# A change to a kernel

A Trainium2 kernel in Tile for eight cores. Each change is traced through the code before it is run; then its result is given, and at the end why.

## The inputs

From the reference program:

~~~python
kernel_name = 'mk_adj_preln_d2_adj_r2_6ce142'
_drawn_inputs = setup_float32
def setup_float32(seed: int=0):
    np.random.seed(seed)
    _w = jnp.asarray
    def _rec_inputs():
        import jax
        import jax.numpy as jnp
        _gk = jax.random.key(0)
        x = -0.0002928 + 1 * jax.random.normal(jax.random.fold_in(_gk, 1), (4096, 256), jnp.float32)
        _w = (1.0 + jnp.arange(4096, dtype=jnp.float32)) ** (-0.5)
        _w = _w / _w.mean()
        _pij = jnp.clip(0.000488281 * _w[:, None] * _w[None, :], 0.0, 1.0)
        _a = jax.random.uniform(jax.random.fold_in(_gk, 2), (4096, 4096)) < _pij
        _af = _a.astype(jnp.float32)
        adj = _af
        return (x, adj)
    x, adj = _rec_inputs()
    def _L0_gnn_setup():
        import jax, jax.numpy as jnp
        import numpy as np
        N = 4096
        D_IN = 256
        HEADS = 8
        DPH = 256 // HEADS
        EDGE_P = 0.01
        key = jax.random.key(0)
        k1, k2, k3 = jax.random.split(key, 3)
        H = jax.random.normal(k1, (N, D_IN), dtype=jnp.float32)
        adj = (jax.random.uniform(k2, (N, N)) < EDGE_P).astype(jnp.float32)
        limit = float(np.sqrt(6.0 / (D_IN + DPH)))
        W = jax.random.uniform(k3, (HEADS, D_IN, DPH), jnp.float32, -limit, limit)
        b = jnp.zeros((HEADS, DPH), jnp.float32)
        return {'H': H, 'adj': adj, 'W': W, 'b': b}
    _L0_gnn_all = _L0_gnn_setup()
    _L0_gnn_in = {k: v for k, v in _L0_gnn_all.items() if k in ('W', 'b')}
    del _L0_gnn_all
    def _L1_gnn_setup():
        import jax, jax.numpy as jnp
        import numpy as np
        N = 4096
        DIN = 256
        DOUT = 256
        key = jax.random.key(0)
        k1, k2, k3 = jax.random.split(key, 3)
        H_in = jax.random.normal(k1, (N, DIN), dtype=jnp.float32)
        u = jax.random.uniform(k2, (N, N), dtype=jnp.float32)
        upper = (u < 0.005).astype(jnp.float32)
        upper = jnp.triu(upper, k=1)
        A = upper + upper.T
        limit = np.sqrt(6.0 / (DIN + DOUT)).astype(np.float32)
        W = jax.random.uniform(k3, (DIN, DOUT), dtype=jnp.float32, minval=-limit, maxval=limit)
        return {'H_in': H_in, 'A': A, 'W': W}
    _L1_gnn_all = _L1_gnn_setup()
    _L1_gnn_in = {k: v for k, v in _L1_gnn_all.items() if k in ('W',)}
    del _L1_gnn_all
    return {'x': x, 'adj': adj, 'L0_gnn_W': _L0_gnn_in['W'], 'L0_gnn_b': _L0_gnn_in['b'], 'L1_gnn_W': _L1_gnn_in['W']}
def setup_float32(seed=0):
    import zlib
    import numpy as np
    out = dict(_drawn_inputs(seed))
    spreads = {'L0_gnn_b': (0.0, 0.1)}
    factors = {}
    for name, (base, spread) in spreads.items():
        noise = np.random.default_rng([zlib.crc32(name.encode()), seed]).standard_normal(out[name].shape)
        drawn = base * np.exp(spread * noise) if base else spread * noise
        out[name] = jnp.asarray(drawn.astype(out[name].dtype))
    for name, factor in factors.items():
        out[name] = (out[name] * factor).astype(out[name].dtype)
    return out
def setup_inputs():
    return {k: jnp.asarray(v).astype(jnp.bfloat16) for k, v in setup_float32(0).items()}
~~~

## The kernel

This version passes the check below.

~~~python
from concourse import bass, mybir
from concourse.libnrt import get_dma_mask_from_physical, logical_to_physical_core_id
from concourse.replica_groups import PhysicalAddress
from concourse.masks import make_identity
AF = mybir.ActivationFunctionType
ALU = mybir.AluOpType
ET = mybir.EngineType
ALL = ("core_a", "core_b", "hbm")
NT = 4
NC = 16
D = 256
HW = 272
def input_shard_spec():
    return {"x": (ALL, None), "adj": (ALL, None)}
def kernel(tc, ins, outs):
    nc = tc.nc
    bf = mybir.dt.bfloat16
    f32 = mybir.dt.float32
    x, adj = ins["x"], ins["adj"]
    W0, b0, W1 = ins["L0_gnn_W"], ins["L0_gnn_b"], ins["L1_gnn_W"]
    out = outs[0]
    groups = [list(range(8))]
    with (
        tc.sbuf_pool(name="sb", bufs=1) as sb,
        tc.sbuf_pool(name="wk", bufs=2) as wk,
        tc.psum_pool(name="tp", bufs=2) as tpp,
        tc.psum_pool(name="mm", bufs=2) as mmp,
        tc.psum_pool(name="l1", bufs=1) as l1p,
    ):
        xo = [sb.tile([128, D], bf, name=f"xo{t}") for t in range(NT)]
        an = [sb.tile([128, 4, 1024], bf, name=f"an{t}") for t in range(NT)]
        H = [sb.tile([128, 8, HW], bf, name=f"H{t}") for t in range(NT)]
        G = [sb.tile([128, 8, D], bf, name=f"G{t}") for t in range(NT)]
        O = [sb.tile([128, 8, D], bf, name=f"O{t}") for t in range(NT)]
        zz = sb.tile([128, D], bf, name="zz")
        adjT = [sb.tile([128, NC, 128], f32, name=f"adjT{t}") for t in range(NT)]
        x1 = [sb.tile([128, D], f32, name=f"x1_{t}") for t in range(NT)]
        xb = [sb.tile([128, D], f32, name=f"xb{t}") for t in range(NT)]
        g = [sb.tile([128, D], bf, name=f"g_{t}") for t in range(NT)]
        dinv = [sb.tile([128, 1], f32, name=f"dinv{t}") for t in range(NT)]
        w0 = sb.tile([128, 2, 8, 32], bf, name="w0")
        w1 = sb.tile([128, 2, D], bf, name="w1")
        bb = sb.tile([128, D], bf, name="bb")
        eps = sb.tile([128, 1], f32, name="eps")
        warm = sb.tile([128, 1], f32, name="warm")
        idb = sb.tile([128, 128], bf, name="idb")
        w0v = w0[:].rearrange("k c h e -> k c (h e)")
        def load_x(t):
            nc.sync.dma_start(out=xo[t][:], in_=x[t * 128 : (t + 1) * 128, :])
        def load_adj(t, q):
            r0 = t * 128 + q * 32
            return nc.sync.dma_start(
                out=an[t][:, q], in_=adj[r0 : r0 + 32, :].rearrange("i (p m) -> p i m", p=4)
            )
        def after(load, done):
            tc.add_manual_dep(
                load.ins,
                done.ins.name,
                mybir.DependencyInfo(mybir.DependencyClass.Sync, mybir.DependencyReason.DATA),
                reason="the broadcast takes the queue first",
            )
        def flip(t, q):
            src = an[t][:, q].bitcast(f32).rearrange("k (b t j c) -> k t c b j", b=2, t=4, j=16)
            nc.vector.transpose(out=adjT[t][:, :, 32 * q : 32 * q + 32], in_=src)
        def lhs(t, s):
            return adjT[t][:, s // 2].bitcast(bf).rearrange("k (n e) -> k n e", e=2)[:, :, s % 2]
        with (
            tc.collective(
                replica_groups=groups,
                shared_outs=[h[:, :, :D] for h in H] + [a[:] for a in G + O],
                sems=13,
            ) as cc,
            tc.manual_schedule(
                engines={ET.PE, ET.DVE, ET.Activation, ET.Pool, ET.SP}
            ),
        ):
            nsem = [0]
            def gather(dst, src, pattern="R (j s) f -> S (R j) s f", sizes={"j": 16}):
                sem = cc.sems[nsem[0]]
                nsem[0] += 1
                inc = cc.remote_dma_broadcast_einops(dst, src, remote_sem=sem, repeat=pattern, sizes=sizes)
                cc.wait_inc(sem, inc, acquire=[dst])
            def collect(dst, o):
                sem = cc.sems[nsem[0]]
                nsem[0] += 1
                for arm in tc.SwitchCoreId([ET.Pool], n=128):
                    rank = arm.logical % 8
                    root = logical_to_physical_core_id(arm.logical - rank, arm.node_id_4)
                    pa = PhysicalAddress.from_phys(root, node_id=arm.node_id_4)
                    cc.remote_dma(
                        dst[:, rank],
                        o[:],
                        remote_sem=sem,
                        pid=pa.pnc,
                        routing_id=pa.rid,
                        dma_engine_mask=get_dma_mask_from_physical(int(arm) % 128, root),
                    )
                    if rank == 0:
                        total = 0
                        for r in range(8):
                            peer = logical_to_physical_core_id(arm.logical + r, arm.node_id_4)
                            total += get_dma_mask_from_physical(peer, root).bit_count()
                        cc.wait_inc(sem, total, acquire=[dst[:]])
            nc.gpsimd.memset(zz[:], 0.0)
            nc.vector.memset(eps[:], 1e-5)
            nc.scalar.activation(out=warm[:], in_=eps[:], func=AF.Abs_reciprocal_sqrt)
            load_x(0)
            load_adj(0, 0)
            load_adj(0, 1)
            load_x(1)
            load_adj(0, 2)
            load_adj(0, 3)
            load_x(2)
            load_x(3)
            for t in range(NT):
                nc.gpsimd.memset(O[t][:], 0.0)
            for t in range(NT):
                nc.gpsimd.memset(H[t][:, :, D : D + 1], 1.0)
            make_identity(nc, idb[:])
            st0 = [sb.tile([128, 6], f32, name=f"st0_{t}") for t in range(NT)]
            mv0 = [sb.tile([128, 2], f32, name=f"mv0_{t}") for t in range(NT)]
            sc0 = [sb.tile([128, 1], f32, name=f"sc0_{t}") for t in range(NT)]
            hc = [sb.tile([128, D], f32, name=f"hc{t}") for t in range(NT)]
            hn = [sb.tile([128, D], bf, name=f"hn{t}") for t in range(NT)]
            def rsqrt(dst, src, bias):
                nc.scalar.activation(out=dst[:], in_=src, func=AF.Abs_reciprocal_sqrt, bias=bias)
            def norm(t):
                nc.vector.bn_stats(out=st0[t][:], in_=xo[t][:])
                nc.vector.bn_aggr(out=mv0[t][:], in_=st0[t][:])
                nc.vector.tensor_scalar(
                    out=hc[t][:], in0=xo[t][:], scalar1=mv0[t][:, 0:1], scalar2=0.0, op0=ALU.subtract, op1=ALU.max
                )
                rsqrt(sc0[t], mv0[t][:, 1:2], eps[:])
                done = nc.vector.tensor_scalar(
                    out=hn[t][:], in0=hc[t][:], scalar1=sc0[t][:], scalar2=None, op0=ALU.mult
                )
                gather(H[t][:, :, :D], hn[t][:])
                return done
            norm(0)
            flip(0, 0)
            flip(0, 1)
            done = norm(1)
            after(load_adj(1, 0), done)
            for q in range(1, 4):
                load_adj(1, q)
            flip(0, 2)
            flip(0, 3)
            norm(2)
            done = norm(3)
            load = nc.sync.dma_start(out=bb[:], in_=b0[:, :].flatten().partition_broadcast(128))
            after(load, done)
            load_adj(2, 0)
            for q in range(1, 4):
                load_adj(2, q)
            for c in range(2):
                nc.sync.dma_start(
                    out=w0[:, c], in_=W0[:, c * 128 : (c + 1) * 128, :].rearrange("h k e -> k h e")
                )
            for q in range(4):
                load_adj(3, q)
            nc.sync.dma_start(out=w1[:], in_=W1[:, :].rearrange("(c k) d -> k c d", c=2))
            for t in range(NT):
                nc.gpsimd.tensor_tensor(out=xb[t][:], in0=xo[t][:], in1=bb[:], op=ALU.add)
            for q in range(4):
                flip(1, q)
            for q in range(4):
                flip(2, q)
            later = []
            count = [0]
            def run_due():
                while later and later[0][0] <= count[0]:
                    later.pop(0)[1]()
            def step(fn):
                fn()
                count[0] += 1
                run_due()
            def at(delay, fn):
                later.append((count[0] + delay, fn))
                later.sort(key=lambda e: e[0])
            acc0 = {}
            acc1 = [l1p.tile([128, 512], f32, name=f"acc1_{t}") for t in range(NT)]
            def keep_warm(n):
                for _ in range(n):
                    nc.tensor.matmul(acc1[3][:, :D], zz[:, :128], zz[:], start=True, stop=True)
            def unit0(t, k, first, last):
                if first:
                    acc0[t] = mmp.tile([128, 512], f32, tag="mm", name=f"acc0_{t}")
                for s in range(8):
                    step(
                        lambda: nc.tensor.matmul(
                            acc0[t][:, : D + 1], lhs(t, 8 * k + s), H[k][:, s, : D + 1],
                            start=(first and s == 0), stop=(last and s == 7),
                        )
                    )
            def end0(t, d):
                acc = acc0[t]
                ah = wk.tile([128, D], bf, name="ah")
                mv = wk.tile([128, 2], f32, name="mv")
                st = wk.tile([128, 6], f32, name="st")
                sc = wk.tile([128, 1], f32, name="sc")
                ahT = wk.tile([128, 2, 128], bf, name="ahT")
                h1 = wk.tile([128, D], bf, name="h1")
                h1T = wk.tile([128, 2, 128], bf, name="h1T")
                nc.scalar.copy(out=ah[:], in_=acc[:, :D])
                rsqrt(dinv[t], acc[:, D : D + 1], 1.0)
                def turn(src, dst):
                    p = tpp.tile([128, 2, 128], bf, tag="tp", name="turn")
                    for c in range(2):
                        nc.tensor.transpose(p[:, c], src[:, c * 128 : (c + 1) * 128], idb[:])
                    nc.scalar.copy(out=dst[:], in_=p[:])
                def m1():
                    up = tpp.tile([128, D], f32, tag="tp", name="up")
                    for c in range(2):
                        nc.tensor.matmul(up[:], ahT[:, c], w0v[:, c], start=c == 0, stop=c == 1)
                    nc.vector.tensor_tensor(out=x1[t][:], in0=up[:], in1=xb[t][:], op=ALU.add)
                    nc.vector.bn_stats(out=st[:], in_=x1[t][:])
                    nc.vector.bn_aggr(out=mv[:], in_=st[:])
                    nc.vector.tensor_scalar(
                        out=h1[:], in0=x1[t][:], scalar1=mv[:, 0:1], scalar2=0.0, op0=ALU.subtract, op1=ALU.max
                    )
                    rsqrt(sc, mv[:, 1:2], eps[:])
                    nc.vector.tensor_tensor(out=sc[:], in0=sc[:], in1=dinv[t][:], op=ALU.mult)
                def m2():
                    gp = tpp.tile([128, D], f32, tag="tp", name="gp")
                    for c in range(2):
                        nc.tensor.matmul(gp[:], h1T[:, c], w1[:, c], start=c == 0, stop=c == 1)
                    nc.vector.tensor_scalar(
                        out=g[t][:], in0=gp[:], scalar1=sc[:], scalar2=None, op0=ALU.mult
                    )
                    gather(G[t][:], g[t][:])
                at(d[0], lambda: turn(ah, ahT))
                at(d[1], m1)
                at(d[2], lambda: turn(h1, h1T))
                at(d[3], m2)
            def unit1(t, k, c0=0, c1=D):
                for s in range(8):
                    step(
                        lambda: nc.tensor.matmul(
                            acc1[t][:, c0:c1], lhs(t, 8 * k + s), G[k][:, s, c0:c1],
                            start=(k == 0 and s == 0), stop=False,
                        )
                    )
            def end1(t, dst, c0=0, c1=D):
                w = c1 - c0
                nc.tensor.matmul(acc1[t][:, c0:c1], idb[:], g[t][:, c0:c1], start=False, stop=True)
                y = wk.tile([128, w], f32, name="y")
                o = sb.tile([128, w], bf, name=f"o{t}_{c0}")
                nc.scalar.activation(out=y[:], in_=acc1[t][:, c0:c1], func=AF.Relu, scale=dinv[t][:])
                nc.vector.tensor_tensor(out=o[:], in0=y[:], in1=x1[t][:, c0:c1], op=ALU.add)
                collect(dst, o)
                ov = out[:, :].rearrange("(r t p) d -> t p r d", r=8, t=4)[t]
                nc.sync.dma_start(out=ov, in_=dst[:])
            keep_warm(30)
            unit0(0, 0, True, False)
            unit0(0, 1, False, False)
            keep_warm(12)
            unit0(1, 0, True, False)
            unit0(1, 1, False, False)
            unit0(0, 2, False, False)
            unit0(1, 2, False, False)
            unit0(0, 3, False, True)
            end0(0, (8, 14, 30, 35))
            unit0(1, 3, False, True)
            end0(1, (8, 28, 52, 58))
            for q in range(4):
                at(8 + q, lambda q=q: flip(3, q))
            for k in range(4):
                unit0(2, k, k == 0, k == 3)
            end0(2, (5, 10, 31, 37))
            for k in range(4):
                unit0(3, k, k == 0, k == 3)
            end0(3, (5, 10, 27, 33))
            for k in range(2):
                for t in range(3):
                    unit1(t, k)
            for t in range(2):
                unit1(t, 2)
            for t in range(2):
                unit1(t, 3)
                end1(t, O[t])
            unit1(2, 2)
            unit1(2, 3)
            end1(2, O[2])
            for k in range(4):
                unit1(3, k)
            end1(3, O[3])
~~~

## The check

Each version is built for the chip and then run in the instruction-level simulator with its race detector on. The run must end, and the outputs must be finite and agree with the reference within bounds. A version can fail by a data race, a semaphore race, a deadlock, NaN or inf, wrong values, a read of memory that it has not written, or a refusal by the build. The simulator fills memory that was never written with NaN and refuses most reads of bytes that still belong to an earlier tile. Tile gives a tile its slot at its first write; tiles of one tag take their slots in the order in which the code first writes them, while other ready work may be reordered; a deadlock over slots is found when the kernel is built. The race detector takes semaphore waits and drains, with what follows from them, as order. Queue order serves between TensorE's matmuls and transposes, except in the row-tile case below; on another engine it does not order a compute instruction's write after an earlier compute instruction's read, whatever the distance. It also counts as data races, when nothing orders them, two engines on one PSUM bank and 32-partition quadrant, reads included; two matmuls from different row tiles of one tiling mode into one bank and quadrant; and two Pool instructions in which different Q7 cores both read or both write the same 16 partitions, the cores being counted from each operand's start partition. A wait on an engine's compute instruction covers its earlier compute instructions. Most reads of SBUF or PSUM bytes last written under another tensor's name are refused, padding included.

## Change 1, to the kernel above

~~~diff
--- before.py
+++ after.py
@@ -1,7 +1,7 @@
 from concourse import bass, mybir
 from concourse.libnrt import get_dma_mask_from_physical, logical_to_physical_core_id
+from concourse.masks import make_identity
 from concourse.replica_groups import PhysicalAddress
-from concourse.masks import make_identity
 AF = mybir.ActivationFunctionType
 ALU = mybir.AluOpType
 ET = mybir.EngineType
@@ -19,20 +19,17 @@
     x, adj = ins["x"], ins["adj"]
     W0, b0, W1 = ins["L0_gnn_W"], ins["L0_gnn_b"], ins["L1_gnn_W"]
     out = outs[0]
-    groups = [list(range(8))]
     with (
         tc.sbuf_pool(name="sb", bufs=1) as sb,
         tc.sbuf_pool(name="wk", bufs=2) as wk,
-        tc.psum_pool(name="tp", bufs=2) as tpp,
-        tc.psum_pool(name="mm", bufs=2) as mmp,
-        tc.psum_pool(name="l1", bufs=1) as l1p,
+        tc.psum_pool(name="mm", bufs=1) as mmp,
+        tc.psum_pool(name="tp", bufs=4) as tpp,
     ):
         xo = [sb.tile([128, D], bf, name=f"xo{t}") for t in range(NT)]
-        an = [sb.tile([128, 4, 1024], bf, name=f"an{t}") for t in range(NT)]
+        an = [[sb.tile([128, 4, 512], bf, name=f"an{t}_{h}") for h in range(2)] for t in range(NT)]
         H = [sb.tile([128, 8, HW], bf, name=f"H{t}") for t in range(NT)]
         G = [sb.tile([128, 8, D], bf, name=f"G{t}") for t in range(NT)]
         O = [sb.tile([128, 8, D], bf, name=f"O{t}") for t in range(NT)]
-        zz = sb.tile([128, D], bf, name="zz")
         adjT = [sb.tile([128, NC, 128], f32, name=f"adjT{t}") for t in range(NT)]
         x1 = [sb.tile([128, D], f32, name=f"x1_{t}") for t in range(NT)]
         xb = [sb.tile([128, D], f32, name=f"xb{t}") for t in range(NT)]
@@ -44,43 +41,43 @@
         eps = sb.tile([128, 1], f32, name="eps")
         warm = sb.tile([128, 1], f32, name="warm")
         idb = sb.tile([128, 128], bf, name="idb")
+        zz = sb.tile([128, D], bf, name="zz")
         w0v = w0[:].rearrange("k c h e -> k c (h e)")
+        acc0 = [mmp.tile([128, 512], f32, name=f"acc0_{t}") for t in range(NT)]
+        acc1 = [a[:, :D] for a in acc0]
         def load_x(t):
             nc.sync.dma_start(out=xo[t][:], in_=x[t * 128 : (t + 1) * 128, :])
-        def load_adj(t, q):
-            r0 = t * 128 + q * 32
-            return nc.sync.dma_start(
-                out=an[t][:, q], in_=adj[r0 : r0 + 32, :].rearrange("i (p m) -> p i m", p=4)
-            )
-        def after(load, done):
-            tc.add_manual_dep(
-                load.ins,
-                done.ins.name,
-                mybir.DependencyInfo(mybir.DependencyClass.Sync, mybir.DependencyReason.DATA),
-                reason="the broadcast takes the queue first",
-            )
-        def flip(t, q):
-            src = an[t][:, q].bitcast(f32).rearrange("k (b t j c) -> k t c b j", b=2, t=4, j=16)
-            nc.vector.transpose(out=adjT[t][:, :, 32 * q : 32 * q + 32], in_=src)
+        def load_adj(t, h):
+            rows = adj[t * 128 : (t + 1) * 128, :].rearrange("r (p b h m) -> p h r b m", p=4, b=2, h=2)
+            for p in range(4):
+                nc.sync.dma_start(
+                    out=an[t][h][32 * p : 32 * p + 32].rearrange("i q (b m) -> i (q b) m", b=2), in_=rows[p, h]
+                )
+        def flip(t, h, q):
+            src = an[t][h][:, q].bitcast(f32).rearrange("k (b t j c) -> k t c b j", b=2, t=2, j=16)
+            nc.vector.transpose(out=adjT[t][:, 8 * h : 8 * h + 8, q::4], in_=src)
+        def flips(t, h):
+            for q in range(4):
+                flip(t, h, q)
         def lhs(t, s):
             return adjT[t][:, s // 2].bitcast(bf).rearrange("k (n e) -> k n e", e=2)[:, :, s % 2]
         with (
             tc.collective(
-                replica_groups=groups,
+                replica_groups=[list(range(8))],
                 shared_outs=[h[:, :, :D] for h in H] + [a[:] for a in G + O],
-                sems=13,
+                sems=12,
             ) as cc,
-            tc.manual_schedule(
-                engines={ET.PE, ET.DVE, ET.Activation, ET.Pool, ET.SP}
-            ),
+            tc.manual_schedule(engines={ET.PE, ET.DVE, ET.Activation, ET.Pool, ET.SP}),
         ):
             nsem = [0]
-            def gather(dst, src, pattern="R (j s) f -> S (R j) s f", sizes={"j": 16}):
+            def gather(dst, src):
                 sem = cc.sems[nsem[0]]
                 nsem[0] += 1
-                inc = cc.remote_dma_broadcast_einops(dst, src, remote_sem=sem, repeat=pattern, sizes=sizes)
+                inc = cc.remote_dma_broadcast_einops(
+                    dst, src, remote_sem=sem, repeat="R (j s) f -> S (R j) s f", sizes={"j": 16}
+                )
                 cc.wait_inc(sem, inc, acquire=[dst])
-            def collect(dst, o):
+            def collect(dst, src):
                 sem = cc.sems[nsem[0]]
                 nsem[0] += 1
                 for arm in tc.SwitchCoreId([ET.Pool], n=128):
@@ -89,7 +86,7 @@
                     pa = PhysicalAddress.from_phys(root, node_id=arm.node_id_4)
                     cc.remote_dma(
                         dst[:, rank],
-                        o[:],
+                        src[:],
                         remote_sem=sem,
                         pid=pa.pnc,
                         routing_id=pa.rid,
@@ -101,29 +98,51 @@
                             peer = logical_to_physical_core_id(arm.logical + r, arm.node_id_4)
                             total += get_dma_mask_from_physical(peer, root).bit_count()
                         cc.wait_inc(sem, total, acquire=[dst[:]])
+            def rsqrt(dst, src, bias):
+                nc.scalar.activation(out=dst[:], in_=src, func=AF.Abs_reciprocal_sqrt, bias=bias)
+            def turn(src, dst):
+                p = tpp.tile([128, 2, 128], bf, tag="tp", name="turn")
+                for c in range(2):
+                    nc.tensor.transpose(p[:, c], src[:, c * 128 : (c + 1) * 128], idb[:])
+                nc.scalar.copy(out=dst[:], in_=p[:])
+            def times(lT, w):
+                p = tpp.tile([128, D], f32, tag="tp", name="prod")
+                for c in range(2):
+                    nc.tensor.matmul(p[:], lT[:, c], w[:, c], start=c == 0, stop=c == 1)
+                return p
+            def keep_warm(n):
+                for _ in range(n):
+                    nc.tensor.matmul(acc1[3], zz[:, :128], zz[:], start=True, stop=True)
             nc.gpsimd.memset(zz[:], 0.0)
             nc.vector.memset(eps[:], 1e-5)
             nc.scalar.activation(out=warm[:], in_=eps[:], func=AF.Abs_reciprocal_sqrt)
             load_x(0)
+            for c in range(2):
+                nc.sync.dma_start(
+                    out=w0[:, c], in_=W0[:, c * 128 : (c + 1) * 128, :].rearrange("h k e -> k h e")
+                )
             load_adj(0, 0)
-            load_adj(0, 1)
             load_x(1)
-            load_adj(0, 2)
-            load_adj(0, 3)
+            load_adj(1, 0)
             load_x(2)
             load_x(3)
-            for t in range(NT):
-                nc.gpsimd.memset(O[t][:], 0.0)
+            load_adj(2, 0)
+            load_adj(3, 0)
+            load_adj(0, 1)
+            nc.sync.dma_start(out=bb[:], in_=b0[:, :].flatten().partition_broadcast(128))
+            load_adj(1, 1)
+            load_adj(2, 1)
+            nc.sync.dma_start(out=w1[:], in_=W1[:, :].rearrange("(c k) d -> k c d", c=2))
+            load_adj(3, 1)
+            make_identity(nc, idb[:])
             for t in range(NT):
                 nc.gpsimd.memset(H[t][:, :, D : D + 1], 1.0)
-            make_identity(nc, idb[:])
             st0 = [sb.tile([128, 6], f32, name=f"st0_{t}") for t in range(NT)]
             mv0 = [sb.tile([128, 2], f32, name=f"mv0_{t}") for t in range(NT)]
             sc0 = [sb.tile([128, 1], f32, name=f"sc0_{t}") for t in range(NT)]
-            hc = [sb.tile([128, D], f32, name=f"hc{t}") for t in range(NT)]
-            hn = [sb.tile([128, D], bf, name=f"hn{t}") for t in range(NT)]
-            def rsqrt(dst, src, bias):
-                nc.scalar.activation(out=dst[:], in_=src, func=AF.Abs_reciprocal_sqrt, bias=bias)
+            hc = [sb.tile([128, D], bf, name=f"hc{t}") for t in range(NT)]
+            hT = [sb.tile([128, 2, 128], bf, name=f"hT{t}") for t in range(NT)]
+            hw = [sb.tile([128, D], bf, name=f"hw{t}") for t in range(NT)]
             def norm(t):
                 nc.vector.bn_stats(out=st0[t][:], in_=xo[t][:])
                 nc.vector.bn_aggr(out=mv0[t][:], in_=st0[t][:])
@@ -131,40 +150,10 @@
                     out=hc[t][:], in0=xo[t][:], scalar1=mv0[t][:, 0:1], scalar2=0.0, op0=ALU.subtract, op1=ALU.max
                 )
                 rsqrt(sc0[t], mv0[t][:, 1:2], eps[:])
-                done = nc.vector.tensor_scalar(
-                    out=hn[t][:], in0=hc[t][:], scalar1=sc0[t][:], scalar2=None, op0=ALU.mult
-                )
-                gather(H[t][:, :, :D], hn[t][:])
-                return done
-            norm(0)
-            flip(0, 0)
-            flip(0, 1)
-            done = norm(1)
-            after(load_adj(1, 0), done)
-            for q in range(1, 4):
-                load_adj(1, q)
-            flip(0, 2)
-            flip(0, 3)
-            norm(2)
-            done = norm(3)
-            load = nc.sync.dma_start(out=bb[:], in_=b0[:, :].flatten().partition_broadcast(128))
-            after(load, done)
-            load_adj(2, 0)
-            for q in range(1, 4):
-                load_adj(2, q)
-            for c in range(2):
-                nc.sync.dma_start(
-                    out=w0[:, c], in_=W0[:, c * 128 : (c + 1) * 128, :].rearrange("h k e -> k h e")
-                )
-            for q in range(4):
-                load_adj(3, q)
-            nc.sync.dma_start(out=w1[:], in_=W1[:, :].rearrange("(c k) d -> k c d", c=2))
-            for t in range(NT):
-                nc.gpsimd.tensor_tensor(out=xb[t][:], in0=xo[t][:], in1=bb[:], op=ALU.add)
-            for q in range(4):
-                flip(1, q)
-            for q in range(4):
-                flip(2, q)
+            def project(t):
+                p = times(hT[t], w0v)
+                nc.scalar.activation(out=hw[t][:], in_=p[:], func=AF.Copy, scale=sc0[t][:])
+                gather(H[t][:, :, :D], hw[t][:])
             later = []
             count = [0]
             def run_due():
@@ -177,110 +166,115 @@
             def at(delay, fn):
                 later.append((count[0] + delay, fn))
                 later.sort(key=lambda e: e[0])
-            acc0 = {}
-            acc1 = [l1p.tile([128, 512], f32, name=f"acc1_{t}") for t in range(NT)]
-            def keep_warm(n):
-                for _ in range(n):
-                    nc.tensor.matmul(acc1[3][:, :D], zz[:, :128], zz[:], start=True, stop=True)
-            def unit0(t, k, first, last):
-                if first:
-                    acc0[t] = mmp.tile([128, 512], f32, tag="mm", name=f"acc0_{t}")
+            def unit0(t, k):
                 for s in range(8):
                     step(
                         lambda: nc.tensor.matmul(
                             acc0[t][:, : D + 1], lhs(t, 8 * k + s), H[k][:, s, : D + 1],
-                            start=(first and s == 0), stop=(last and s == 7),
+                            start=(k == 0 and s == 0), stop=(k == 3 and s == 7),
                         )
                     )
             def end0(t, d):
                 acc = acc0[t]
-                ah = wk.tile([128, D], bf, name="ah")
                 mv = wk.tile([128, 2], f32, name="mv")
                 st = wk.tile([128, 6], f32, name="st")
                 sc = wk.tile([128, 1], f32, name="sc")
-                ahT = wk.tile([128, 2, 128], bf, name="ahT")
                 h1 = wk.tile([128, D], bf, name="h1")
                 h1T = wk.tile([128, 2, 128], bf, name="h1T")
-                nc.scalar.copy(out=ah[:], in_=acc[:, :D])
                 rsqrt(dinv[t], acc[:, D : D + 1], 1.0)
-                def turn(src, dst):
-                    p = tpp.tile([128, 2, 128], bf, tag="tp", name="turn")
-                    for c in range(2):
-                        nc.tensor.transpose(p[:, c], src[:, c * 128 : (c + 1) * 128], idb[:])
-                    nc.scalar.copy(out=dst[:], in_=p[:])
-                def m1():
-                    up = tpp.tile([128, D], f32, tag="tp", name="up")
-                    for c in range(2):
-                        nc.tensor.matmul(up[:], ahT[:, c], w0v[:, c], start=c == 0, stop=c == 1)
-                    nc.vector.tensor_tensor(out=x1[t][:], in0=up[:], in1=xb[t][:], op=ALU.add)
-                    nc.vector.bn_stats(out=st[:], in_=x1[t][:])
-                    nc.vector.bn_aggr(out=mv[:], in_=st[:])
-                    nc.vector.tensor_scalar(
-                        out=h1[:], in0=x1[t][:], scalar1=mv[:, 0:1], scalar2=0.0, op0=ALU.subtract, op1=ALU.max
-                    )
+                nc.vector.tensor_tensor(out=x1[t][:], in0=acc[:, :D], in1=xb[t][:], op=ALU.add)
+                nc.vector.bn_stats(out=st[:], in_=x1[t][:])
+                nc.vector.bn_aggr(out=mv[:], in_=st[:])
+                nc.vector.tensor_scalar(
+                    out=h1[:], in0=x1[t][:], scalar1=mv[:, 0:1], scalar2=0.0, op0=ALU.subtract, op1=ALU.max
+                )
+                def scale():
                     rsqrt(sc, mv[:, 1:2], eps[:])
+                    turn(h1, h1T)
                     nc.vector.tensor_tensor(out=sc[:], in0=sc[:], in1=dinv[t][:], op=ALU.mult)
-                def m2():
-                    gp = tpp.tile([128, D], f32, tag="tp", name="gp")
-                    for c in range(2):
-                        nc.tensor.matmul(gp[:], h1T[:, c], w1[:, c], start=c == 0, stop=c == 1)
-                    nc.vector.tensor_scalar(
-                        out=g[t][:], in0=gp[:], scalar1=sc[:], scalar2=None, op0=ALU.mult
-                    )
+                def send():
+                    p = times(h1T, w1)
+                    nc.vector.tensor_scalar(out=g[t][:], in0=p[:], scalar1=sc[:], scalar2=None, op0=ALU.mult)
                     gather(G[t][:], g[t][:])
-                at(d[0], lambda: turn(ah, ahT))
-                at(d[1], m1)
-                at(d[2], lambda: turn(h1, h1T))
-                at(d[3], m2)
-            def unit1(t, k, c0=0, c1=D):
+                at(d[0], scale)
+                at(d[1], send)
+            def unit1(t, k):
                 for s in range(8):
                     step(
                         lambda: nc.tensor.matmul(
-                            acc1[t][:, c0:c1], lhs(t, 8 * k + s), G[k][:, s, c0:c1],
-                            start=(k == 0 and s == 0), stop=False,
+                            acc1[t], lhs(t, 8 * k + s), G[k][:, s], start=(k == 0 and s == 0), stop=False
                         )
                     )
-            def end1(t, dst, c0=0, c1=D):
-                w = c1 - c0
-                nc.tensor.matmul(acc1[t][:, c0:c1], idb[:], g[t][:, c0:c1], start=False, stop=True)
-                y = wk.tile([128, w], f32, name="y")
-                o = sb.tile([128, w], bf, name=f"o{t}_{c0}")
-                nc.scalar.activation(out=y[:], in_=acc1[t][:, c0:c1], func=AF.Relu, scale=dinv[t][:])
-                nc.vector.tensor_tensor(out=o[:], in0=y[:], in1=x1[t][:, c0:c1], op=ALU.add)
-                collect(dst, o)
-                ov = out[:, :].rearrange("(r t p) d -> t p r d", r=8, t=4)[t]
-                nc.sync.dma_start(out=ov, in_=dst[:])
-            keep_warm(30)
-            unit0(0, 0, True, False)
-            unit0(0, 1, False, False)
-            keep_warm(12)
-            unit0(1, 0, True, False)
-            unit0(1, 1, False, False)
-            unit0(0, 2, False, False)
-            unit0(1, 2, False, False)
-            unit0(0, 3, False, True)
-            end0(0, (8, 14, 30, 35))
-            unit0(1, 3, False, True)
-            end0(1, (8, 28, 52, 58))
-            for q in range(4):
-                at(8 + q, lambda q=q: flip(3, q))
-            for k in range(4):
-                unit0(2, k, k == 0, k == 3)
-            end0(2, (5, 10, 31, 37))
-            for k in range(4):
-                unit0(3, k, k == 0, k == 3)
-            end0(3, (5, 10, 27, 33))
-            for k in range(2):
-                for t in range(3):
+            def end1(t):
+                nc.tensor.matmul(acc1[t], idb[:], g[t][:], start=False, stop=True)
+                y = wk.tile([128, D], f32, name="y")
+                o = sb.tile([128, D], bf, name=f"o{t}")
+                nc.scalar.activation(out=y[:], in_=acc1[t], func=AF.Relu, scale=dinv[t][:])
+                nc.vector.tensor_tensor(out=o[:], in0=y[:], in1=x1[t][:], op=ALU.add)
+                collect(O[t], o)
+                nc.sync.dma_start(
+                    out=out[:, :].rearrange("(r t p) d -> t p r d", r=8, t=4)[t], in_=O[t][:]
+                )
+            keep_warm(10)
+            norm(0)
+            turn(hc[0], hT[0])
+            keep_warm(1)
+            project(0)
+            norm(1)
+            flips(0, 0)
+            keep_warm(6)
+            turn(hc[1], hT[1])
+            keep_warm(2)
+            project(1)
+            keep_warm(3)
+            norm(2)
+            flips(1, 0)
+            norm(3)
+            flips(2, 0)
+            unit0(0, 0)
+            unit0(1, 0)
+            turn(hc[2], hT[2])
+            keep_warm(4)
+            project(2)
+            unit0(2, 0)
+            turn(hc[3], hT[3])
+            unit0(0, 1)
+            project(3)
+            for t in range(NT):
+                nc.gpsimd.tensor_tensor(out=xb[t][:], in0=xo[t][:], in1=bb[:], op=ALU.add)
+            for t in range(NT):
+                nc.gpsimd.memset(O[t][:], 0.0)
+            unit0(1, 1)
+            unit0(2, 1)
+            flips(3, 0)
+            unit0(3, 0)
+            unit0(3, 1)
+            flips(0, 1)
+            unit0(0, 2)
+            unit0(0, 3)
+            flip(1, 1, 0)
+            flip(1, 1, 1)
+            end0(0, (15, 20))
+            flip(1, 1, 2)
+            flip(1, 1, 3)
+            unit0(1, 2)
+            unit0(1, 3)
+            flips(2, 1)
+            end0(1, (15, 20))
+            unit0(2, 2)
+            unit0(2, 3)
+            flips(3, 1)
+            end0(2, (15, 20))
+            unit0(3, 2)
+            unit0(3, 3)
+            end0(3, (15, 20))
+            for k in range(3):
+                for t in range(2):
                     unit1(t, k)
             for t in range(2):
-                unit1(t, 2)
-            for t in range(2):
                 unit1(t, 3)
-                end1(t, O[t])
-            unit1(2, 2)
-            unit1(2, 3)
-            end1(2, O[2])
-            for k in range(4):
-                unit1(3, k)
-            end1(3, O[3])
+                end1(t)
+            for t in range(2, NT):
+                for k in range(4):
+                    unit1(t, k)
+                end1(t)
~~~

### Trace

1. The hunks in order.
- Imports: two lines swap.
- Pools: `mm` goes to bufs=1, `tp` to bufs=4, and `l1` is gone. `an` becomes 4x2 tiles [128,4,512], and `zz` moves.
- `acc0` is four named PSUM tiles made once, and `acc1` is a view `a[:, :D]` of them.
- `load_adj`, `flip` and `flips` take a half `h`, and `after` is removed.
- `sems=12`, the gather pattern is inlined, and `collect` is renamed inside.
- `rsqrt`, `turn` and `keep_warm` are hoisted, and `times` is new.
- Loads are reordered, and the `O` memsets move later.
- `norm` ends at `hc` (now bf16). `project` applies W0 before the broadcast, with new tiles `hT` and `hw`.
- `unit0`, `end0`, `unit1` and `end1` are simplified, and the schedule is rewritten.

2. PSUM room. `mm` holds acc0_0 to acc0_3, one bank each; `tp` has one tag with four one-bank slots. The total is 4 + 4 = 8 banks, exactly what a partition has. SBUF: `an` keeps 32 KiB in total; `hc` drops 2 KiB, `hn` goes, and `hT` and `hw` cost 2 KiB each. Growth is nil.

3. Do `load_adj` shapes agree? Source `rows[p, h]` comes from "r (p b h m) -> p h r b m", m = 4096/16 = 256, so it is [128,2,256]. The destination is 32 partitions as [32,8,256]. Both hold 65536 elements in 256-element runs. In element order, row r = 4i+q lands at partition 32p+i, slot q, columns b*256+m. The two sides' dims differ, but their flat order is consistent and each innermost run is 512 bytes. By the Trainium skill's DMA page the slowest dims 32 and 128 give k = 16, so each engine gets 2 partitions against 8 rows, equal bytes.

4. Does `flip` put columns where `lhs` looks? A slot of 512 bf16 is 256 words, word = b*128 + tt*64 + j*4 + c. The adjacency column is p*1024 + b*512 + h*256 + tt*128 + j*8 + 2c + e. With k = 2h+tt this is R*512 + k*128 + j*8 + s, where R = 2p+b and s = 2c+e. The destination chunk is 8h+4tt+c = 4k+c, and `lhs(t, 8k+s)` reads chunk 4k + s//2, element s%2. The partition is 32p+16b+j = 16R+j, matching "S (R j) s f". The free index `q::4` gives q+4i, which is the row. First trip (h=0, q=0) fills columns 0,4,..,124 of chunks 0-7; the last (h=1, q=3) fills 3,7,..,127 of chunks 8-15. All 128 columns of each chunk are filled by four flips.

5. Is every chunk written before use? `flips(0,0)` and `flips(1,0)` precede `unit0(0,0)` and `unit0(1,0)`; `flips(2,0)` precedes `unit0(2,0)`; `flips(3,0)` precedes `unit0(3,0)`. `unit0(0,2)` follows `flips(0,1)`. `unit0(1,2)` follows all four `flip(1,1,*)`, two of them around `end0(0)`. Halves 2 and 3 likewise precede. No unwritten read arises here.

6. Is projecting first equal? relu(x-mean)*rstd then adj then W0 is linear after the relu; `project` forms (hc W0)*sc0 row by row, and `x1 = acc + xb` adds x and b. The degree column D of `H` is still 1.0 and outside the gathered columns. `AF.Copy` with `scale=sc0[t][:]` is an ACTIVATE with a per-partition scale, reading fp32 PSUM and writing SBUF. The transposes take bf16 `hc` into a bf16 PSUM tile with bf16 `idb`, as before. Rounding to bf16 moves but does not multiply.

7. Does `acc1` sharing a bank with `acc0` lose sums? `keep_warm` writes acc0_3 with start=True; its last call, `keep_warm(4)`, comes before `unit0(3,0)`, which starts afresh. `unit1(0,0)` starts bank 0 only after `end0(0)` issued both reads, so Tile holds the write behind them. Within a bank no two groups are open. `end1` adds the identity product with start=False to set bits. Nothing is cleared midway.

8. `end0` now reads one bank from two engines: ACT `rsqrt(dinv[t], acc[:, D : D + 1], 1.0)` and DVE `in0=acc[:, :D]`. The PSUM page says reads against reads collide too. Both accesses are to the same tensor `acc0_t`, and Tile's bank tracking serialises any same-bank pair of two engines within a tensor. That suspicion closes. The other PSUM tiles have one reader engine each.

9. Delays and slots. Let `end0(0)` be at count 0: scale at 15, send at 20. `end0(1)` at 16 gives 31 and 36; `end0(2)` at 32 gives 47 and 52; `end0(3)` at 48 gives 63 and 68. `wk` has two slots: the third `sc`, `h1T` and others are first written at 32 or later, after send(0) at 20; the fourth at 48 or later, after 36. `unit1(0,0)` starts at 48 (G[0] sent at 20), `unit1(0,1)` at 64 (G[1] at 36), `unit1(0,2)` at 80 (G[2] at 52), `unit1(0,3)` at 96 (G[3] at 68). All gathers are issued before their reads, and no slot waits on later code.

10. Semaphores: 4 gathers of H, 4 of G, 4 collects = 12 indices, 0 to 11, against `sems=12`. The earlier 13 had one spare. The removed `after` only ordered loads behind the DVE write that feeds a broadcast; no data depended on it, as each part of an `an` tile is written once.

11. Does the moved `nc.gpsimd.memset(O[t][:], 0.0)` race with peers writing rank 0's `O`? It now follows `make_identity`, the H memsets and the `xb` adds, so PE and DVE waits on those no longer cover it. A peer sends its `O` part after `unit1(t,3)`, which needs rank 0's G[3] broadcast, traced well after the memset; but issue order on Pool is not completion. On rank 0 itself `collect` names `dst[:, rank]`, so Tile orders it after the local memset, and the collective has ready signals that peers wait for. Where those are placed is not in the printed lines. This remains the open risk; no printed line shows it unordered for certain.

12. Pool operands all start at partition 0, so each Q7 core keeps its own 16 partitions. Cross-core waiting: every core sends H[0] and H[1] before `unit0(0,0)`, and H[2] and H[3] after work needing only H[0] and H[1]. `unit0(0,2)` follows `project(2)`. No cycle appears.

13. Weighing: layout, sums, slots and semaphore counts close. The riskiest new access is the two-engine read of `acc`, closed by Tile's serialising within `acc0_t`; the late `O` memset is the residual doubt, which would be a data race. The forecast is a pass.

Verdict before the run: it passes the check (chance of passing: 74 in 100).

### Result

The version failed with a data race.

~~~text
concourse.bass_interp.WorkerRaceCondition: Worker process crashed during simulation: 1 (exit code 1)
Worker 1 raised bass_rust.RaceCondition: Multi-core race on O0_126: prior op issued by core 0, current op issued by core 0 (detected on core 0)
WRITE(O0_126) without proper synchronization with prior op WRITE(O0_126) which is core 0 Pool instruction #17, but this WRITE is only synchronized with core 0 Pool instructions through #16.
Prior Instruction I-371 :  PL Memset out=[dt.bfloat16@O0_126_set:[[2048, 128], [1, 2048]]] mode=Const constant=0  update:S[Pool_88]++1 layer=timed_kernel
Current Instruction I-645 :  PL RemoteDMAHostgenTriggerAnt wait:S[monotonic_255]>=R[Pool_monotonic_255_cnt] out=[dt.bfloat16@O0_126_set:[[2048, 128], [1, 256]]] in=[dt.bfloat16@o0_637_set:[[256, 128], [1, 256]]] local_sem_update=SyncUpdate(sync_type='semaphore', id=126, ant_name='DMAHOSTGEN1_88', update_mode='sem-add-imm', update_value=16, update_reg=None) dma_engine_masks=[65535] alu_ops=[0] n_srcs=[1] n_dsts=[1] dst_core_ids=[4] dst_routing_ids=[0] dst_write_sems=[109] dst_write_sem_names=['collective_8_88'] src_core_ids=[256] src_read_sems=[256] src_read_sem_names=['']  layer=timed_kernel
Prior Instruction Traceback:
File "kernel.py", line 246, in kernel
nc.gpsimd.memset(O[t][:], 0.0)
Current Instruction Traceback:
File "kernel.py", line 276, in kernel
end1(t)
File "kernel.py", line 214, in end1
collect(O[t], o)
File "kernel.py", line 87, in collect
cc.remote_dma(
~~~

## Trying a fix

The message sets core 0's Pool #17, the memset of `O0_126`, against core 0's own send in `collect(O[t], o)`, which writes that tile and is synchronised with Pool only through #16. Step 11 suspected this memset but took the own-core case as ordered by Tile; queue order on Pool does not serve here. The send follows the DVE write of `o`, and DVE last took up Pool's progress in `end0(3)`, which needs the `xb[3]` add. The change traces the four `O` memsets right after the `xb` adds, so that add is evidently #16 and no later wait reaches them. Before, they preceded the `H` memsets, the identity and the adds. A repair can put them ahead of Pool work that DVE waits for. Tracing them just before the `xb` adds covers `O[0]` to `O[3]`, and keeps them late.

~~~diff
--- before.py
+++ after.py
@@ -242,7 +242,7 @@
             project(3)
             for t in range(NT):
+                nc.gpsimd.memset(O[t][:], 0.0)
+            for t in range(NT):
                 nc.gpsimd.tensor_tensor(out=xb[t][:], in0=xo[t][:], in1=bb[:], op=ALU.add)
-            for t in range(NT):
-                nc.gpsimd.memset(O[t][:], 0.0)
             unit0(1, 1)
             unit0(2, 1)
~~~

`x1[3]` waits for the `xb[3]` add, now behind all four memsets. Every `o` is written later on DVE, so each send inherits that order. A peer sends only after reading core 0's `G[3]`, which comes from `g[3]`, also later on DVE. No count or space changes, and the memsets wait on nothing new. The residual risk is a second fault in the later `end1` calls that this race hid. Chance of passing: 88 in 100.

The patched version was refused by the build.

~~~text
(StreamTranspose: I-270)Source Kernel "test_kernel:timed_kernel"File "kernel.py",line 58 [INTERNAL_ERROR] [NCC_IXCG824] StreamTranspose src pattern num_elem must be 1 - Please open a support ticket at https:/issues/new. You may also be able to obtain more information using the 'XLA_IR_DEBUG' and 'XLA_HLO_DEBUG' environment variables.
~~~

### A second try, on top of the first

The first race is no longer reported; a fault that it likely hid now shows. The build refuses the `StreamTranspose` at line 58, the `nc.vector.transpose` of `flip`, for its source pattern. That source has four free dims, 2x4x2x16 (t, c, b, j). The earlier `flip` had four as well, 4x4x2x16, but wrote `32 * q : 32 * q + 32`, unit step. The change writes `q::4`: 32 elements of step 4 span 128, the chunk step, so eight chunks can fold into one run of 256. That is likely what leaves no place for the outer source dim; the message does not say which dim must be 1. A repair restores the unit-step destination, with slot q loaded with rows 32q+i instead of 4i+q, and drops t from each transpose's source. Splitting `load_adj` over b keeps its patterns at three dims.

~~~diff
--- before.py
+++ after.py
@@ -49,12 +49,17 @@
             nc.sync.dma_start(out=xo[t][:], in_=x[t * 128 : (t + 1) * 128, :])
         def load_adj(t, h):
-            rows = adj[t * 128 : (t + 1) * 128, :].rearrange("r (p b h m) -> p h r b m", p=4, b=2, h=2)
+            rows = adj[t * 128 : (t + 1) * 128, :].rearrange(
+                "(q i) (p b h m) -> p h b i q m", q=4, p=4, b=2, h=2
+            )
             for p in range(4):
-                nc.sync.dma_start(
-                    out=an[t][h][32 * p : 32 * p + 32].rearrange("i q (b m) -> i (q b) m", b=2), in_=rows[p, h]
-                )
+                for b in range(2):
+                    nc.sync.dma_start(
+                        out=an[t][h][32 * p : 32 * p + 32, :, 256 * b : 256 * b + 256], in_=rows[p, h, b]
+                    )
         def flip(t, h, q):
             src = an[t][h][:, q].bitcast(f32).rearrange("k (b t j c) -> k t c b j", b=2, t=2, j=16)
-            nc.vector.transpose(out=adjT[t][:, 8 * h : 8 * h + 8, q::4], in_=src)
+            for u in range(2):
+                c0 = 8 * h + 4 * u
+                nc.vector.transpose(out=adjT[t][:, c0 : c0 + 4, 32 * q : 32 * q + 32], in_=src[:, u])
         def flips(t, h):
             for q in range(4):
~~~

Each transpose now has source dims 4x2x16 and a destination of four chunks by 32 adjacent columns, simpler than the earlier accepted form. Column 32q+i holds row 32q+i, chunk 8h+4u+c still matches `lhs`, and both sides of a load are [32, 4, 256]. Loads of `adj` rise from 32 to 64 and transposes from 32 to 64. The risk is a build limit other than the destination's step, or another hidden refusal. Chance of passing: 80 in 100.

The patched version passed the check.

The run confirms that both messages are gone; the patched version was not run on a chip. The patch cures the race: every send to `O` now inherits its memset. The `xb` adds now queue behind those memsets, and `adj` loads and transposes double to 64 each. The kernel before the change passed with four source dims and a unit-step destination, which points at the step. No run tested three source dims with the `q::4` destination, and the folding of chunks stays a guess.

## Why change 1 failed

By the stated check, a wait on an engine's compute instruction covers its earlier compute instructions and none after it. The message shows that Pool's queue order does not order these two writes for the detector. Before the change, waits on the H memsets, `make_identity` and the `xb` adds covered the `O` memsets ahead of them.

The second fault is one of form: the build must be able to encode a transpose's access patterns, even where every element maps rightly. The runs bear out that a unit-step destination is accepted with three source dims, and, in the kernel before the change, with four. They do not show that the source had to lose a dim.

On a chip only the checker objects as far as the printed code shows: the send follows the memset in the Pool queue, at the far end of the layer-1 chain (not run).

The trace in hindsight. Step 11 reached the right buffer and noted that "PE and DVE waits on those no longer cover it". It then closed the local pair on the ground that `collect` names `dst[:, rank]`. No printed line or rule gives that order, and the step turned to peers and ready signals.

The printed code allowed the check. Listing Pool's compute work in order, sends left out, gives zz, identity, H, `xb`, `O`, so no later compute on Pool carries a wait that would cover the `O` memsets. No compute engine reads `O`, so nothing on another engine waits for its memset before the send.

Step 13 then ranked the two-engine read of `acc` as the riskiest access; the result shows the late memset was. Step 4's element mapping holds on recount, but it did not ask whether the build takes the new pattern. The printed text could raise that doubt, since `q::4` was a new form, but not settle it. The patched version changes both the destination and the source.

To carry over. When a Pool memset of a remote-DMA destination moves later in the Pool order, find the wait on it or on a later Pool compute instruction that the send inherits, or an explicit drain. A position earlier in the same queue is not that wait. A transpose pattern that maps every element rightly can still be refused by the build.
